# A change to a kernel

A Trainium2 kernel in raw Bass. Each change is traced through the code before it is run; then its result is given, and at the end why.

## The inputs

From the reference program:

~~~python
kernel_name = 'mk_xattn_ffn_d1_seqx_r8_81d914'
~~~

The reference program's inputs, by name, type and shape:

~~~text
x: float32 [8, 56, 128]
ctx_1024: float32 [8, 1500, 128]
mask_BxS_ik0: int32 [8, 56]
L0_xattn_Wq: float32 [128, 1024]
L0_xattn_Wkv: float32 [128, 2048]
L0_xattn_Wout: float32 [1024, 128]
L0_xattn_bout: float32 [128]
L0_ffn_w1: float32 [8, 128, 512]
L0_ffn_b1: float32 [8, 512]
L0_ffn_w2: float32 [8, 512, 128]
L0_ffn_b2: float32 [8, 128]
~~~

## The kernel

This version passes the check below. Parts that the changes do not touch are left out, as marked.

~~~python
from contextlib import ExitStack
import concourse.bass as bass
from concourse import mybir
F32 = mybir.dt.float32
F32R = mybir.dt.float32r
I32 = mybir.dt.int32
ALU = mybir.AluOpType
ACT = mybir.ActivationFunctionType
AX = mybir.AxisListType
HEADS = 16
DIM_HEAD = 64
SCALE = DIM_HEAD ** -0.5
MASK_NEG = 1000000.0
LN_EPS = 1e-5
GELU_CUBIC = 0.044715
GELU_SLOPE = 2.0 * (2.0 / 3.141592653589793) ** 0.5
P = 128
class Batch:
    def __init__(self, i, off):
        self.i, self.off, self.parity = i, off, off % 2
    def at(self, c, k):
        if self.i is None:
            return c * self.off + k
        return self.i * (2 * c) + (c * self.off + k)
    def later(self, n):
        return Batch(self.i, self.off + n)
    def pick(self, t):
        return t[:, self.off, :] if self.i is None else t[:, bass.ds(self.at(1, 0), 1), :].rearrange("p a q -> p (a q)")
class Tally:
    def __init__(self, per_round, rounds):
        self.per_round, self.rounds, self.n, self.i, self.start = per_round, rounds, 0, None, 0
    def enter(self, i):
        self.i, self.start = i, self.n
    def leave(self):
        assert self.n - self.start == self.per_round, (self.n - self.start, self.per_round)
        self.i, self.n = None, self.start + self.per_round * self.rounds
    def value(self, n=None):
        n = self.n if n is None else n
        return n if self.i is None else self.i * self.per_round + n
    def add(self):
        self.n += 1
        return self.value()
def wait(eng, sem, value):
    if not isinstance(value, int) or value > 0:
        eng.wait_ge(sem, value)
def xattn_ffn(nc, x_pairs, ctx, ctx_t, mask_q, wq_t, wk_t, wv_t, w_out, b_out, w1, b1_t, w2, b2, out):
    B, N, D = out.shape
    M = ctx.shape[1]
    E, _, FF = w1.shape
    TM = 12
    MT = M // TM
    Q = HEADS * N
    QT = Q // P
    CH = Q // 2
    KM = 3
    MC = M // KM
    PAIRS = B // 2
    ROUNDS = PAIRS - 1
    FT = FF // P
    HP = HEADS // 2
    TOK = 64
    RING = 3
    assert D == P and MT * TM == M and QT * P == Q and MC * KM == M and E == B and TM % RING == 0
    CTXT_LO_AT, QK_LO_AT, CTX_LO_AT = [2, 6, 7], [2, 3], [7, 8, 9]
    REFINE_AT, ATT_N_AT, CTX_HI_AT, Z_AT = (3, 3), (4, 3), (3, 2), (6, 2)
    QK_HI_AT = (0, 0)
    CTXT_HI_AT = [(0, 1), (0, 2), (1, 0)]
    MAX_AT = [
# ... lines 69 to 73 left out
    SUM_AT, Y_AT, ZT_AT, HID_AT, OUT_AT = (3, 0), (5, 2), (7, 2), (8, 1), (11, 2)
    SUM_DRAINED = (3, 2)
    FOLD_AT = [(3, 0), (3, 1), (3, 2), (4, 0)]
    SHIFT_AT = (0, 1)
    SEEDED = TM - 2
    assert all(len(m) == QT * KM and SHIFT_AT < m[0] for m in MAX_AT)
    FIRST_JOBS = 2 + 2 * QT * KM + 2 + 4
    ROUND_JOBS = 2 * (QT * KM + 2 + 2) + 4
    with ExitStack() as stack:
        def sb(name, shape, dt=F32):
            return stack.enter_context(nc.sbuf_tensor(name, shape, dt))
        def sem(name):
            return stack.enter_context(nc.semaphore(name))
        ctx_raw = sb("ctx_raw", [P, TM, D])
        ctxt_raw = sb("ctxt_raw", [P, M])
        ctx_hi = sb("ctx_hi", [P, 2, TM, D], F32R)
        ctx_lo = sb("ctx_lo", [P, 2, TM, D], F32R)
        ctxt_hi = sb("ctxt_hi", [P, 2, M], F32R)
        ctxt_lo = sb("ctxt_lo", [P, 2, M], F32R)
        qk = sb("qk", [P, B, Q])
        qk_hi = sb("qk_hi", [P, 2, Q], F32R)
        qk_lo = sb("qk_lo", [P, 2, Q], F32R)
        ex = sb("ex", [P, RING, Q])
        ex_hi = sb("ex_hi", [P, RING, Q], F32R)
        ex_lo = sb("ex_lo", [P, RING, Q], F32R)
        ex_sum = sb("ex_sum", [P, 2, Q])
        shift_diag = sb("shift_diag", [P, QT, P], F32R)
        shift_row = sb("shift_row", [P, Q])
# ... lines 102 to 140 left out
        ps_s = stack.enter_context(nc.psum_tensor("ps_s", [P, 2, 2, 512], F32))
        ps_a = stack.enter_context(nc.psum_tensor("ps_a", [P, 2, 512], F32))
        ps_x = stack.enter_context(nc.psum_tensor("ps_x", [P, 2, 512], F32))
        x_in, wvo_in, small_in = sem("x_in"), sem("wvo_in"), sem("small_in")
        wqk_in = [sem("wqk_in_first_half"), sem("wqk_in_second_half")]
        ctxt_in, ctx_in, ffn_in, out_stored = sem("ctxt_in"), sem("ctx_in"), sem("ffn_in"), sem("out_stored")
        const_step, ident_ready = sem("const_step"), sem("ident_ready")
        fold_filled, fold_drained = sem("fold_filled"), sem("fold_drained")
        later_filled, later_drained = sem("later_filled"), sem("later_drained")
        xn_ready, qk_filled, qk_drained = sem("xn_ready"), sem("qk_filled"), sem("qk_drained")
        ctxt_hi_ready, ctxt_lo_ready = sem("ctxt_hi_ready"), sem("ctxt_lo_ready")
        ctx_hi_ready, ctx_lo_ready = sem("ctx_hi_ready"), sem("ctx_lo_ready")
        qk_hi_ready, qk_lo_ready = sem("qk_hi_ready"), sem("qk_lo_ready")
        shift_ready, seeded = sem("shift_ready"), sem("seeded")
        scores_ready, ex_ready, ex_hi_ready, ex_lo_ready = sem("scores_ready"), sem("ex_ready"), sem("ex_hi_ready"), sem("ex_lo_ready")
        ex_summed, pv_done, att_ready = sem("ex_summed"), sem("pv_done"), sem("att_ready")
        job_ready, job_free = sem("job_ready"), sem("job_free")
        inv_ready, att_n_ready = sem("inv_ready"), sem("att_n_ready")
# ... lines 159 to 162 left out
        block = stack.enter_context(nc.Block())
        def half(t):
            return t.rearrange("p (c q) -> p c q", c=2)
        def folded_heads(w, n):
            return w[:, :, :].rearrange("p (j r) d -> p r j d", r=2)[:, n % 2, 4 * (n // 2):4 * (n // 2) + 4, :]
        def tokens_of(first, end):
            return xn_t[:, first:end, :].rearrange("p i (e n) -> p (i e) n", e=2)[:, :, 0:N]
        def later_bank(h):
            return ps_a[:, h % 2, 0:(B - 2) * N].rearrange("p (b n) -> p b n", n=N)
        def new_jobs():
            return Tally(ROUND_JOBS, ROUNDS)
        @block.sync
        def _(sp):
            sp.dma_start(x_tok[:, :, :], x_pairs).then_inc(x_in, 16)
            for half_in, j in zip(wqk_in, (0, HP // 2)):
                for w, w_t in enumerate((wq_t, wk_t)):
                    sp.dma_start(wqk_raw[:, w, j:j + HP // 2], w_t[:, j:j + HP // 2]).then_inc(half_in, 16)
            def load_batch(b):
                n = b.at(1, 0)
                wait(sp, ctxt_lo_ready, b.at(KM, 0))
                sp.dma_start(ctxt_raw[:, :], ctx_t[bass.ds(n, 1), :, :].rearrange("a d m -> d (a m)")).then_inc(ctxt_in, 16)
                wait(sp, ctx_lo_ready, b.at(KM, 0))
                sp.dma_start(ctx_raw[0:MT, :, :], ctx[bass.ds(n, 1), :, :].rearrange("a (t p) d -> p (a t) d", t=TM)).then_inc(ctx_in, 16)
            def load_experts(i):
                sp.dma_start(w1_sb[:, :, :], w1[bass.ds(i * 2, 2), :, :].rearrange("e d f -> d e f")).then_inc(ffn_in, 16)
                for e in range(2):
                    sp.dma_start(w2_sb[:, e, :, :], w2[bass.ds(i * 2 + e, 1), :, :].rearrange("a (t p) d -> p (a t) d", p=P)).then_inc(ffn_in, 16)
            def store_batch(i, e):
                sp.dma_start(out[bass.ds(i * 2 + e, 1), :, :].rearrange("a n d -> (a n) d"),
                             out_sb[TOK * e:TOK * e + N, :]).then_inc(out_stored, 16)
            def store_pair(i, drained):
                sp.wait_ge(job_free, drained)
                for e in range(2):
                    store_batch(i, e)
                sp.wait_ge(out_stored, i * 32 + 32)
            load_batch(Batch(None, 0))
            sp.dma_start(mask_sb[:, :], mask_q).then_inc(small_in, 16)
            sp.dma_start(b1_sb[:, :], b1_t).then_inc(small_in, 16)
            sp.dma_start(b2_sb[:, :, :], b2).then_inc(small_in, 16)
            sp.dma_start(bout_sb[:, :], b_out).then_inc(small_in, 16)
            sp.dma_start(wvo_raw[:, 0], wv_t).then_inc(wvo_in, 16)
            sp.dma_start(wvo_raw[:, 1], w_out).then_inc(wvo_in, 16)
            load_experts(0)
            load_batch(Batch(None, 1))
# ... lines 207 to 220 left out
        def _(pe):
            jobs = new_jobs()
            def job():
                wait(pe, job_free, jobs.value(jobs.n - 1))
                bank = jobs.n % 2
                jobs.add()
                return ps_x[:, bank, :]
            def fold(bank, raw, n):
                j0, r = 4 * (n // 2), n % 2
                for j in range(j0, j0 + 4):
                    mm = nc.tensor.matmul(bank[:, (j - j0) * P:(j - j0 + 1) * P],
                                          raw[64 * r:64 * r + 64, 0, j, :], raw[64 * r:64 * r + 64, 1, j, :],
                                          start=True, stop=True)
                return mm
            def fold_qk(n):
                wait(pe, fold_drained, n - 1)
                pe.wait_ge(wqk_in[n // 2], 32)
                fold(ps_a[:, n % 2, :], wqk_raw, n).then_inc(fold_filled, 1)
            def fold_vo_job(n):
                bank = job()
                if n == 0:
                    pe.wait_ge(wvo_in, 32)
                fold(bank, wvo_raw, n).then_inc(job_ready, 1)
            def queries(bank, j):
                for k in range(4):
                    mm = nc.tensor.matmul(bank[:, k * 2 * N:(k + 1) * 2 * N].rearrange("p (b n) -> p b n", n=N),
                                          w_qk[:, 4 * j + k, :], tokens_of(0, 1), start=True, stop=True)
                mm.then_inc(qk_filled, 1)
            def later_queries(h):
                wait(pe, later_drained, h - 1)
                nc.tensor.matmul(later_bank(h), w_qk[:, h, :], tokens_of(1, PAIRS), start=True, stop=True).then_inc(later_filled, 1)
            def scores(b, t, between):
                u = b.parity
                seed = t >= 2
                if seed:
                    pe.wait_ge(seeded, b.at(SEEDED, t - 1))
                else:
                    wait(pe, ex_hi_ready, b.at(TM, t - 1))
                if t == 0:
                    if b.i is None and b.off == 0:
                        pe.wait_ge(qk_drained, HEADS // 4)
                    pe.wait_ge(ctxt_lo_ready, b.at(KM, KM))
                    pe.wait_ge(qk_lo_ready, b.at(2, 2))
                rows = slice(t * MT, (t + 1) * MT)
# ... lines 265 to 272 left out
                if not seed:
                    pe.wait_ge(shift_ready, b.at(1, 1))
                    for c in range(2):
                        mm = shift_rows(dst[c], MT, c, start=False)
                mm.then_inc(scores_ready, 1)
            def shift_rows(dst, rows, c, start):
                diag = shift_diag[:, :, :].rearrange("p t q -> p (t q)")
                return nc.tensor.matmul(dst, ones_r[:, 0:rows], diag[:, c * CH:(c + 1) * CH], start=start, stop=True)
            def probs_ctx(b, t, between=None):
                u = b.parity
                pe.wait_ge(ex_lo_ready, b.at(TM, t + 1))
                if t == 0:
                    pe.wait_ge(ctx_lo_ready, b.at(KM, KM))
                    wait(pe, att_ready, b.at(1, 0))
                    if b.i is None and b.off == 0:
                        pe.wait_ge(later_drained, HEADS)
                terms = [(ctx_hi, ex_hi), (ctx_hi, ex_lo), (ctx_lo, ex_hi)]
                for n, (a, e) in enumerate(terms):
                    if n == 2 and between is not None:
                        between()
                    for c in range(2):
                        mm = nc.tensor.matmul(ps_a[:, c, 0:CH], a[0:MT, u, t, :], e[0:MT, t % RING, c * CH:(c + 1) * CH],
                                              start=(t == 0 and n == 0), stop=(t == TM - 1 and n == 2))
                mm.then_inc(pv_done, 1)
            def max_job(b, k, t):
                bank = job()
                u = b.parity
                nc.tensor.matmul(bank[:, 0:MC], qk_hi[:, u, t * P:(t + 1) * P], ctxt_hi[:, u, k * MC:(k + 1) * MC],
                                 start=True, stop=True).then_inc(job_ready, 1)
            def sum_jobs(b):
                pe.wait_ge(ex_summed, b.at(TM - 1, TM - 1))
                for c in range(2):
                    nc.tensor.matmul(job()[:, 0:CH], ones[0:MT, :], ex_sum[0:MT, b.parity, c * CH:(c + 1) * CH],
                                     start=True, stop=True).then_inc(job_ready, 1)
            def y_job(pair):
                bank = job()
                for h in range(HEADS):
                    if h == 0:
                        pe.wait_ge(att_n_ready, 1 + (pair.at_pair(1, 2) if pair.half is None else B - 1 + pair.half))
                    if h == HP and pair.half == 1:
                        pe.wait_ge(att_n_ready, 1 + B + 1)
                    mm = nc.tensor.matmul(bank[pair.tokens(), 0:D], att_n[:, h, pair.tokens()], w_vo[:, h, :],
                                          start=(h == 0), stop=(h == HEADS - 1))
                mm.then_inc(job_ready, 1)
            zt_drained = [None]
            def zt_job(pair):
                bank = job()
                pe.wait_ge(z_ready, pair.at_pair(1))
                tokens = pair.tokens()
                nc.tensor.transpose(bank[:, tokens], z[tokens, :], ident[tokens, tokens]).then_inc(job_ready, 1)
                zt_drained[0] = jobs.value()
            def hidden_job(pair):
                bank = job()
                pe.wait_ge(job_free, zt_drained[0])
                pe.wait_ge(ffn_in, pair.at_pair(1, 48))
                for e in pair.experts():
                    for f in range(FT):
                        g = e * FT + f
                        mm = nc.tensor.matmul(bank[:, g * TOK:(g + 1) * TOK], w1_sb[:, e, f * P:(f + 1) * P],
                                              z_t[:, e * TOK:(e + 1) * TOK], start=True, stop=True)
                mm.then_inc(job_ready, 1)
            def out_job(pair):
                bank = job()
                pe.wait_ge(gelu_ready, pair.at_pair(1))
                for e in pair.experts():
                    for f in range(FT):
                        mm = nc.tensor.matmul(bank[e * TOK:(e + 1) * TOK, 0:D], hid[:, e * FT + f, :], w2_sb[:, e, f, :],
                                              start=(f == 0), stop=(f == FT - 1))
                mm.then_inc(job_ready, 1)
            def iteration(b, prepare=True, pair=None):
                def jobs_at(at):
                    if at == SHIFT_AT:
                        for c in range(2):
                            shift_rows(job()[:, 0:CH], P, c, start=True).then_inc(job_ready, 1)
                    if b.off == 0 and at in FOLD_AT:
                        fold_vo_job(FOLD_AT.index(at))
                    if b.off > 0 and at == SUM_AT:
                        sum_jobs(b.later(-1))
                    if prepare and at in MAX_AT[b.parity]:
                        k, t = divmod(MAX_AT[b.parity].index(at), QT)
                        if t == 0:
                            pe.wait_ge(ctxt_hi_ready, b.later(1).at(KM, k + 1))
                        if (k, t) == (0, 0):
                            pe.wait_ge(qk_hi_ready, b.later(1).at(1, 0))
                        max_job(b.later(1), k, t)
                    if pair is not None:
                        for place, do in ((Y_AT, y_job), (ZT_AT, zt_job), (HID_AT, hidden_job), (OUT_AT, out_job)):
                            if at == place:
                                do(pair)
                for t in range(TM):
                    scores(b, t, lambda: jobs_at((t, 0)))
                    jobs_at((t, 1))
                    if t >= 2:
                        probs_ctx(b, t - 2, lambda: jobs_at((t, 2)))
                    elif b.off > 0:
                        probs_ctx(b.later(-1), TM - 2 + t, lambda: jobs_at((t, 2)))
                    else:
                        jobs_at((t, 2))
            def xnt_job(first, end, step):
                bank = job()
                pe.wait_ge(xn_ready, step)
                for i in range(first, end):
                    mm = nc.tensor.transpose(bank[:, (i - first) * P:(i - first + 1) * P], xn_tok[:, i, :], ident[:, :])
                mm.then_inc(job_ready, 1)
            def keep_clock(n):
                for _ in range(n):
                    nc.tensor.matmul(ps_s[:, 1, 1, 0:P], ones[:, :], ones[:, :], start=True, stop=True)
# ... lines 380 to 388 left out
            def next_max():
                nonlocal maxima
                t, k = divmod(maxima, KM)
                pe.wait_ge(qk_drained, -(-(t + 1) * P // (4 * N)))
                pe.wait_ge(ctxt_hi_ready, k + 1)
                max_job(first, k, t)
                maxima += 1
            def first_queries(j):
                if j % 2 == 0:
                    pe.wait_ge(fold_drained, j + 2)
                queries(ps_s[:, j // 2, j % 2, :], j)
# ... lines 400 to 435 left out
        def _(act):
            jobs = new_jobs()
            steps = Tally(2 * 2 + 1 + 1, ROUNDS)
            def exponentials(b, t):
                slot = t % RING
                src = ps_s[0:MT, t % 2, :, 0:CH]
                act.wait_ge(scores_ready, b.at(TM, t + 1))
                wait(act, ex_lo_ready, b.at(TM, t - RING + 1))
                wait(act, ex_summed, b.at(TM - 1, max(t - RING, 1)) if t >= RING else b.at(TM - 1, t - RING + 1))
                nc.scalar.activation(half(ex[0:MT, slot, :]), src, ACT.Exp, scale=SCALE).then_inc(ex_ready, 1)
                wait(act, pv_done, b.at(TM, t - RING + 1))
                nc.scalar.activation(half(ex_hi[0:MT, slot, :]), src, ACT.Exp, scale=SCALE).then_inc(ex_hi_ready, 1)
            def seed(b, t):
                act.wait_ge(ex_hi_ready, b.at(TM, t - 1))
                if t == 2:
                    act.wait_ge(job_free, jobs.value())
                nc.scalar.copy(ps_s[0:MT, t % 2, :, 0:CH], half(shift_row[0:MT, :])).then_inc(seeded, 1)
            def ctx_hi_chunk(b, k):
                act.wait_ge(ctx_in, b.at(16, 16))
                tiles = slice(k * TM // KM, (k + 1) * TM // KM)
                nc.scalar.copy(ctx_hi[0:MT, b.parity, tiles, :], ctx_raw[0:MT, tiles, :]).then_inc(ctx_hi_ready, 1)
            def att_out(b):
                act.wait_ge(pv_done, b.at(TM, TM))
                act.wait_ge(att_n_ready, b.at(1, 1))
                nc.scalar.copy(half(att[:, :]), ps_a[:, :, 0:CH]).then_inc(att_ready, 1)
            def inverse_sums(b):
                act.wait_ge(att_n_ready, b.at(1, 1))
                logs = []
                def logarithm(c):
                    n = jobs.n
                    jobs.add()
                    act.wait_ge(job_ready, jobs.value(n + 1))
                    nc.scalar.activation(log_sum[:, c * CH:(c + 1) * CH], ps_x[:, n % 2, 0:CH], ACT.Ln).then_inc(act_step, 1)
                    logs.append(steps.add())
                def inverse(c):
                    cols = slice(c * CH, (c + 1) * CH)
                    act.wait_ge(act_step, logs[c])
                    nc.scalar.activation(inv_sum[:, cols], log_sum[:, cols], ACT.Exp, scale=-1.0).then_inc(inv_ready, 1)
                logarithm(0)
                if b.off == B - 1:
# ... lines 476 to 481 left out
            def inverse_std(rows, first, end, value):
                act.wait_ge(var_ready, value)
                nc.scalar.activation(logv[rows, first:end], veps[rows, first:end], ACT.Ln).then_inc(act_step, 1)
                act.wait_ge(act_step, steps.add())
                nc.scalar.activation(rstd0[rows, first:end], logv[rows, first:end], ACT.Exp, scale=-0.5).then_inc(rstd_ready, 1)
            def gelu_exp(pair):
                act.wait_ge(gelu_in_ready, pair.at_pair(1))
                g = pair.tokens(2 * FT)
                nc.scalar.activation(hid_e[:, g, :], hid_u[:, g, :], ACT.Exp, scale=-GELU_SLOPE).then_inc(gelu_exp_ready, 1)
            def gelu_sigmoid(pair):
                act.wait_ge(gelu_capped, pair.at_pair(1))
                g = pair.tokens(2 * FT)
                nc.scalar.activation(hid_e[:, g, :], hid_u[:, g, :], ACT.Ln, bias=1.0).then_inc(act_step, 1)
                act.wait_ge(act_step, steps.add())
                nc.scalar.activation(hid_u[:, g, :], hid_e[:, g, :], ACT.Exp, scale=-1.0).then_inc(sigmoid_ready, 1)
            def iteration(b, prepare=True, pair=None):
                for t in range(TM):
                    if t == 0:
                        jobs.n += 2
                    if t == SUM_AT[0] and b.off > 0:
                        jobs.n += sum(at < SUM_AT for at in MAX_AT[b.parity]) if prepare else 0
                        inverse_sums(b.later(-1))
                        jobs.n += sum(at > SUM_AT for at in MAX_AT[b.parity]) if prepare else 0
                        jobs.n += 4 if pair is not None else 0
                    if pair is not None:
                        if t == Y_AT[0] + 1:
                            inverse_std(pair.tokens(), 0, 1, pair.at_pair(3))
                        if t == HID_AT[0] + 2:
                            gelu_exp(pair)
                        if t == HID_AT[0] + 3:
                            gelu_sigmoid(pair)
                    exponentials(b, t)
                    if t == 1 and b.off > 0:
                        att_out(b.later(-1))
                    if t + 2 < TM:
                        seed(b, t + 2)
            def drain_fold(n):
                act.wait_ge(fold_filled, n + 1)
                nc.scalar.copy(folded_heads(w_qk, n), ps_a[:, n % 2, :].rearrange("p (j d) -> p j d", d=P)).then_inc(fold_drained, 1)
            def drain_queries(j):
                act.wait_ge(qk_filled, j + 1)
                src = ps_s[:, j // 2, j % 2, 0:8 * N].rearrange("p (k e n) -> p k e n", k=4, e=2)
                cols = slice(j * 4 * N, (j + 1) * 4 * N)
                nc.scalar.copy(qk_hi[:, 0, cols].rearrange("p (k n) -> p k n", n=N), src[:, :, 0, :])
                nc.scalar.copy(qk[:, 0:2, cols].rearrange("p e (k n) -> p k e n", n=N), src).then_inc(qk_drained, 1)
            def drain_later_queries(h):
                act.wait_ge(later_filled, h + 1)
                nc.scalar.copy(qk[:, 2:B, h * N:(h + 1) * N], later_bank(h)).then_inc(later_drained, 1)
            nc.scalar.preload_act_table_set("natural_log_exp_and_others")
            inverse_std(slice(0, P), 0, 1, 1)
# ... lines 532 to 539 left out
            drain_queries(3)
            for h in range(HEADS):
                drain_later_queries(h)
                if h % 3 == 2 and h // 3 < KM:
                    ctx_hi_chunk(Batch(None, 0), h // 3)
            jobs.n = 2 + QT * KM
            iteration(Batch(None, 0))
            jobs.n = FIRST_JOBS
# ... lines 548 to 563 left out
        def _(dve):
# ... lines 565 to 567 left out
            def step(ins):
                ins.then_inc(vec_step, 1)
                dve.wait_ge(vec_step, steps.add())
            def filled():
                n = jobs.n
                dve.wait_ge(job_ready, jobs.value(n + 1))
                jobs.add()
                return ps_x[:, n % 2, :]
            def lo_part(b, t):
                slot = t % RING
                dve.wait_ge(ex_hi_ready, b.at(TM, t + 1))
                wait(dve, pv_done, b.at(TM, t - RING + 1))
                nc.vector.tensor_tensor(ex_lo[0:MT, slot, :], ex[0:MT, slot, :], ex_hi[0:MT, slot, :].bitcast(F32),
                                        ALU.subtract).then_inc(ex_lo_ready, 1)
            def max_part(k, t):
                nc.vector.tensor_reduce(chunk_max[:, k, t:t + 1], filled()[:, 0:MC], AX.X, ALU.max).then_inc(job_free, 1)
            def shifts(b):
                dve.wait_ge(job_free, jobs.value())
                step(nc.vector.tensor_reduce(row_max[:, 0, :], chunk_max[:, :, :].rearrange("p k t -> p t k"), AX.X, ALU.max))
                pen = negpen[:, b.off * QT:(b.off + 1) * QT] if b.i is None else negpen[:, bass.ds(b.at(QT, 0), QT)]
                step(nc.vector.scalar_tensor_tensor(out=row_max[:, 1, :], in0=row_max[:, 0, :], scalar=SCALE, in1=pen,
                                                    op0=ALU.mult, op1=ALU.add))
                step(nc.vector.scalar_tensor_tensor(out=row_max[:, 2, :], in0=row_max[:, 1, :], scalar=-1.0, in1=pen,
                                                    op0=ALU.mult, op1=ALU.add))
                nc.vector.tensor_tensor(shift_diag[:, :, :],
                                        ident8[:, :].unsqueeze(1).to_broadcast([P, QT, P]),
                                        row_max[:, 2, :].unsqueeze(2).to_broadcast([P, QT, P]), ALU.mult).then_inc(shift_ready, 1)
            def ctxt_hi_chunk(b, k):
                dve.wait_ge(ctxt_in, b.at(16, 16))
                nc.vector.tensor_copy(ctxt_hi[:, b.parity, k * MC:(k + 1) * MC], ctxt_raw[:, k * MC:(k + 1) * MC]).then_inc(ctxt_hi_ready, 1)
            def ctx_hi_chunk(b, k):
                dve.wait_ge(ctx_in, b.at(16, 16))
                tiles = slice(k * TM // KM, (k + 1) * TM // KM)
                nc.vector.tensor_copy(ctx_hi[0:MT, b.parity, tiles, :], ctx_raw[0:MT, tiles, :]).then_inc(ctx_hi_ready, 1)
            def qk_hi_part(b):
                wait(dve, scores_ready, b.at(TM, -TM))
                nc.vector.tensor_copy(qk_hi[:, b.parity, :], b.pick(qk)).then_inc(qk_hi_ready, 1)
            def drain_sum(b, c):
                bank = filled()
                cols = slice(c * CH, (c + 1) * CH)
                dve.wait_ge(inv_ready, b.at(2, c + 1))
                nc.vector.tensor_tensor(log_sum[:, cols], bank[:, 0:CH], inv_sum[:, cols], ALU.mult).then_inc(job_free, 1)
                drained[0] = jobs.value()
            def refine_inverse(first=0, end=HEADS):
                cols = slice(first * N, end * N)
                dve.wait_ge(job_free, drained[0])
                step(nc.vector.scalar_tensor_tensor(out=inv_sum[:, cols], in0=log_sum[:, cols], scalar=2.0, in1=inv_sum[:, cols],
                                                    op0=ALU.subtract, op1=ALU.mult, reverse0=True))
            def normalise_att(b, first=0, end=HEADS):
                cols = slice(first * N, end * N)
                dve.wait_ge(att_ready, b.at(1, 1))
                nc.vector.tensor_tensor(att_n[:, first:end, TOK * b.parity:TOK * b.parity + N],
                                        att[:, cols].rearrange("p (h n) -> p h n", n=N),
                                        inv_sum[:, cols].rearrange("p (h n) -> p h n", n=N), ALU.mult).then_inc(att_n_ready, 1)
            def refine_rstd(rows, first, end, value):
                c = slice(first, end)
                dve.wait_ge(rstd_ready, value)
                step(nc.vector.tensor_tensor(corr[rows, c], veps[rows, c], rstd0[rows, c], ALU.mult))
                step(nc.vector.tensor_tensor(rstd[rows, c], corr[rows, c], rstd0[rows, c], ALU.mult))
                step(nc.vector.tensor_scalar(corr[rows, c], rstd[rows, c], -0.5, 1.5, ALU.mult, ALU.add))
                step(nc.vector.tensor_tensor(rstd[rows, c], corr[rows, c], rstd0[rows, c], ALU.mult))
            def residual(pair):
                r = pair.tokens()
                bank = filled()
                nc.vector.tensor_tensor(x1[r, :], bank[r, 0:D], pair.pick(x_tok)[r], ALU.add).then_inc(job_free, 1)
                dve.wait_ge(job_free, jobs.value())
                step(nc.vector.bn_stats(stats[r, 0, :], x1[r, :]))
                nc.vector.tensor_tensor(x2[r, :], x1[r, :], pair.pick(b2_sb)[r], ALU.add)
                step(nc.vector.bn_aggr(meanvar[r, 0, :], stats[r, 0, :]))
                nc.vector.tensor_scalar(veps[r, 0:1], meanvar[r, 0, 1:2], LN_EPS, None, ALU.add).then_inc(var_ready, 1)
            def normalise(pair):
                r = pair.tokens()
                refine_rstd(r, 0, 1, pair.at_pair(3))
                nc.vector.tensor_scalar(z[r, :], x1[r, :], meanvar[r, 0, 0:1], rstd[r, 0:1], ALU.subtract, ALU.mult).then_inc(z_ready, 1)
            def z_transposed(pair):
                r = pair.tokens()
                nc.vector.tensor_copy(z_t[:, r], filled()[:, r]).then_inc(job_free, 1)
            def hidden(pair):
                bank = filled().rearrange("p (g n) -> p g n", n=TOK)
                n = 2 * FT
                g = pair.tokens(n)
                b1 = b1_sb[:, pair.off * n:(pair.off + 1) * n] if pair.i is None else b1_sb[:, bass.ds(pair.i * n, n)]
                nc.vector.tensor_tensor(hid[:, g, :], bank[:, g, :], b1.unsqueeze(2).to_broadcast([P, n, TOK])[:, g, :],
                                        ALU.add).then_inc(job_free, 1)
                dve.wait_ge(job_free, jobs.value())
                step(nc.vector.scalar_tensor_tensor(out=hid_e[:, g, :], in0=hid[:, g, :], scalar=GELU_CUBIC, in1=hid[:, g, :],
                                                    op0=ALU.mult, op1=ALU.mult))
                nc.vector.scalar_tensor_tensor(out=hid_u[:, g, :], in0=hid_e[:, g, :], scalar=1.0, in1=hid[:, g, :],
                                               op0=ALU.add, op1=ALU.mult).then_inc(gelu_in_ready, 1)
            def gelu_cap(pair):
                dve.wait_ge(gelu_exp_ready, pair.at_pair(1))
                g = pair.tokens(2 * FT)
                nc.vector.tensor_scalar(hid_u[:, g, :], hid_e[:, g, :], 2.0 ** 63, None, ALU.min).then_inc(gelu_capped, 1)
            def gelu(pair):
                dve.wait_ge(sigmoid_ready, pair.at_pair(1))
                g = pair.tokens(2 * FT)
                nc.vector.tensor_tensor(hid[:, g, :], hid[:, g, :], hid_u[:, g, :], ALU.mult).then_inc(gelu_ready, 1)
            def output(pair):
                r = pair.tokens()
                nc.vector.tensor_tensor(out_sb[r, :], filled()[r, 0:D], x2[r, :], ALU.add).then_inc(job_free, 1)
            def folded(n):
                nc.vector.tensor_copy(folded_heads(w_vo, n), filled().rearrange("p (j d) -> p j d", d=P)).then_inc(job_free, 1)
            def xn_transposed(first, end):
                nc.vector.tensor_copy(xn_t[:, first:end, :].rearrange("p i n -> p (i n)"),
                                      filled()[:, 0:(end - first) * P]).then_inc(job_free, 1)
            def iteration(b, prepare=True, pair=None):
                def drain(at):
                    if at == SHIFT_AT:
                        wait(dve, seeded, b.at(SEEDED, 0))
                        for c in range(2):
                            nc.vector.tensor_copy(shift_row[:, c * CH:(c + 1) * CH], filled()[:, 0:CH]).then_inc(job_free, 1)
                    if b.off == 0 and at in FOLD_AT:
                        folded(FOLD_AT.index(at))
                    if b.off > 0 and at == SUM_DRAINED:
                        for c in range(2):
                            drain_sum(b.later(-1), c)
                    if prepare and at in MAX_AT[b.parity]:
                        max_part(*divmod(MAX_AT[b.parity].index(at), QT))
                    if pair is not None:
                        if at == Y_AT:
                            residual(pair)
                        if at == ZT_AT:
                            z_transposed(pair)
                        if at == HID_AT:
                            hidden(pair)
                        if at == OUT_AT:
                            output(pair)
                def between(at):
                    if prepare and at == QK_HI_AT:
                        qk_hi_part(b.later(1))
                    if prepare and at in CTXT_HI_AT:
                        ctxt_hi_chunk(b.later(1), CTXT_HI_AT.index(at))
                    if b.off > 0 and at == REFINE_AT:
                        refine_inverse()
                    if b.off > 0 and at == ATT_N_AT:
                        normalise_att(b.later(-1))
                    if prepare and at == CTX_HI_AT:
                        for k in range(KM):
                            ctx_hi_chunk(b.later(1), k)
                    if pair is not None and at == Z_AT:
                        normalise(pair)
                    if pair is not None and at == (HID_AT[0] + 2, 1):
                        gelu_cap(pair)
                    if pair is not None and at == (HID_AT[0] + 3, 1):
                        gelu(pair)
                    if prepare and at == (TM - 1, 1):
                        shifts(b.later(1))
                for t in range(TM):
                    drain((t, 0))
                    between((t, 0))
                    if t > 0:
                        lo_part(b, t - 1)
                    elif b.off > 0:
                        lo_part(b.later(-1), TM - 1)
                    between((t, 1))
                    drain((t, 1))
                    between((t, 2))
                    drain((t, 2))
                    between((t, 3))
            def statistics(first, end):
                for i in range(first, end):
                    nc.vector.bn_stats(stats[:, i, :], x_tok[:, i, :]).then_inc(vec_step, 1)
                    steps.add()
                dve.wait_ge(vec_step, steps.value())
                for i in range(first, end):
                    nc.vector.bn_aggr(meanvar[:, i, :], stats[:, i, :]).then_inc(vec_step, 1)
                    steps.add()
                dve.wait_ge(vec_step, steps.value())
                nc.vector.tensor_scalar(veps[:, first:end], meanvar[:, first:end, 1], LN_EPS, None, ALU.add).then_inc(var_ready, 1)
            def norm_x(first, end, value):
                refine_rstd(slice(0, P), first, end, value)
                for i in range(first, end):
                    ins = nc.vector.tensor_scalar(xn_tok[:, i, :], x_tok[:, i, :], meanvar[:, i, 0:1], rstd[:, i:i + 1],
                                                  ALU.subtract, ALU.mult)
                ins.then_inc(xn_ready, 1)
# ... lines 743 to 764 left out
            iteration(Batch(None, 0))
            dve.wait_ge(att_n_ready, 1)
            with dve.Fori(0, ROUNDS) as i:
                jobs.enter(i)
# ... lines 769 to 772 left out
            steps.leave()
            last = Batch(None, B - 1)
            iteration(last, prepare=False, pair=Pair(None, ROUNDS, half=0))
            lo_part(last, TM - 1)
            for c in range(2):
                drain_sum(last, c)
                refine_inverse(c * HP, (c + 1) * HP)
# ... lines 780 to 789 left out
        def _(pool):
            def add_tile(b, t):
                pool.wait_ge(ex_ready, b.at(TM, t + 1))
                dst = ex_sum[0:MT, b.parity, :]
                left = ex[0:MT, 0, :] if t == 1 else dst
                if t > 1:
                    pool.wait_ge(ex_summed, b.at(TM - 1, t - 1))
                nc.gpsimd.tensor_tensor(dst, left, ex[0:MT, t % RING, :], ALU.add).then_inc(ex_summed, 1)
            def qk_lo_chunk(b, c):
                if b.i is None and b.off == 0:
                    pool.wait_ge(qk_drained, 2 * (c + 1))
                else:
                    pool.wait_ge(qk_hi_ready, b.at(1, 0))
                cols = slice(c * CH, (c + 1) * CH)
                nc.gpsimd.tensor_tensor(qk_lo[:, b.parity, cols], b.pick(qk)[:, cols], qk_hi[:, b.parity, cols].bitcast(F32),
                                        ALU.subtract).then_inc(qk_lo_ready, 1)
            def ctxt_lo_chunk(b, k):
                pool.wait_ge(ctxt_hi_ready, b.at(KM, k + 1))
                cols = slice(k * MC, (k + 1) * MC)
                nc.gpsimd.tensor_tensor(ctxt_lo[:, b.parity, cols], ctxt_raw[:, cols], ctxt_hi[:, b.parity, cols].bitcast(F32),
                                        ALU.subtract).then_inc(ctxt_lo_ready, 1)
            def ctx_lo_chunk(b, k):
                pool.wait_ge(ctx_hi_ready, b.at(KM, k + 1))
                tiles = slice(k * TM // KM, (k + 1) * TM // KM)
                nc.gpsimd.tensor_tensor(ctx_lo[0:MT, b.parity, tiles, :], ctx_raw[0:MT, tiles, :],
                                        ctx_hi[0:MT, b.parity, tiles, :].bitcast(F32), ALU.subtract).then_inc(ctx_lo_ready, 1)
            def iteration(b, prepare=True):
                for t in range(TM):
                    if t > 0:
                        add_tile(b, t)
                    if b.off == 0 and t == FOLD_AT[-1][0] + 2:
                        pool.wait_ge(job_free, FIRST_JOBS - sum(at > FOLD_AT[-1] for at in MAX_AT[0]))
                        nc.gpsimd.memset(att_n[:, :, :], 0.0).then_inc(att_n_ready, 1)
                    if prepare and t in QK_LO_AT:
                        qk_lo_chunk(b.later(1), QK_LO_AT.index(t))
                    if prepare and t in CTXT_LO_AT:
                        ctxt_lo_chunk(b.later(1), CTXT_LO_AT.index(t))
                    if prepare and t in CTX_LO_AT:
                        ctx_lo_chunk(b.later(1), CTX_LO_AT.index(t))
            nc.gpsimd.memset(ident[:, :], 0.0).then_inc(const_step, 1)
            pool.wait_ge(const_step, 1)
            nc.gpsimd.affine_select(out=ident[:, :], in_=ident[:, :], compare_op=ALU.not_equal, fill=1.0, base=0,
                                    pattern=[[-1, P]], channel_multiplier=1).then_inc(ident_ready, 1)
            for k in range(KM):
                ctxt_lo_chunk(Batch(None, 0), k)
            for c in range(2):
                qk_lo_chunk(Batch(None, 0), c)
            for k in range(KM):
                ctx_lo_chunk(Batch(None, 0), k)
            iteration(Batch(None, 0))
            with pool.Fori(0, ROUNDS) as i:
                iteration(Batch(i, 1))
                iteration(Batch(i, 2))
            iteration(Batch(None, B - 1), prepare=False)
class Pair:
    def __init__(self, i, off=0, half=None):
        self.i, self.off, self.half = i, off, half
    def at_pair(self, k, c=1):
        later = 1 if self.half == 1 and c == 1 else 0
        return c * (self.off + k) + later if self.i is None else self.i * c + c * (self.off + k)
    def pick(self, t):
        return t[:, self.off, :] if self.i is None else t[:, bass.ds(self.i + self.off, 1), :].rearrange("p a d -> p (a d)")
    def tokens(self, width=P):
        return slice(0, width) if self.half is None else slice(self.half * width // 2, (self.half + 1) * width // 2)
    def experts(self):
        return (0, 1) if self.half is None else (self.half,)
def kernel(x, ctx_1024, mask_BxS_ik0, L0_xattn_Wq, L0_xattn_Wkv, L0_xattn_Wout, L0_xattn_bout,
# ... lines 857 to 860 left out
    x, ctx, mask, wq, wkv, wout, bout, w1, b1, w2, b2 = (
        np.asarray(a) for a in (x, ctx_1024, mask_BxS_ik0, L0_xattn_Wq, L0_xattn_Wkv, L0_xattn_Wout, L0_xattn_bout,
                                L0_ffn_w1, L0_ffn_b1, L0_ffn_w2, L0_ffn_b2))
    B, N, D = x.shape
# ... lines 865 to 867 left out
    mask_q = np.tile(mask, (1, HEADS)).reshape(B, -1, P).transpose(2, 0, 1).reshape(P, -1)
# ... lines 869 to 882 left out
    args = [nc.dram_tensor(k, a.shape, mybir.dt.from_np(a.dtype), kind="ExternalInput").ap() for k, a in arrays.items()]
    out = nc.dram_tensor("out_y", (B, N, D), F32, kind="ExternalOutput").ap()
# ... lines 885 to 888 left out
~~~

## The check

Each version is built for the chip and then run in the instruction-level simulator with its race detector on. The run must end, and the outputs must be finite and agree with the reference within bounds. A version can fail by a data race, a semaphore race, a deadlock, NaN or inf, wrong values, a read of memory that it has not written, or a refusal by the build. The simulator fills memory that was never written with NaN and refuses most reads of bytes that still belong to an earlier tile.

## Change 1, to the kernel above

~~~diff
--- before.py
+++ after.py
@@ -59,10 +59,10 @@
     FT = FF // P
     HP = HEADS // 2
     TOK = 64
-    RING = 3
+    RING = 6
     assert D == P and MT * TM == M and QT * P == Q and MC * KM == M and E == B and TM % RING == 0
-    CTXT_LO_AT, QK_LO_AT, CTX_LO_AT = [2, 6, 7], [2, 3], [7, 8, 9]
-    REFINE_AT, ATT_N_AT, CTX_HI_AT, Z_AT = (3, 3), (4, 3), (3, 2), (6, 2)
+    CTXT_LO_AT, QK_LO_AT = [2, 6, 7], [2, 3]
+    REFINE_AT, ATT_N_AT, Z_AT = (3, 3), (4, 3), (6, 2)
     QK_HI_AT = (0, 0)
     CTXT_HI_AT = [(0, 1), (0, 2), (1, 0)]
     MAX_AT = [
@@ -84,18 +84,14 @@
             return stack.enter_context(nc.sbuf_tensor(name, shape, dt))
         def sem(name):
             return stack.enter_context(nc.semaphore(name))
-        ctx_raw = sb("ctx_raw", [P, TM, D])
+        ctx_sb = sb("ctx_sb", [P, 2, TM, D])
         ctxt_raw = sb("ctxt_raw", [P, M])
-        ctx_hi = sb("ctx_hi", [P, 2, TM, D], F32R)
-        ctx_lo = sb("ctx_lo", [P, 2, TM, D], F32R)
         ctxt_hi = sb("ctxt_hi", [P, 2, M], F32R)
         ctxt_lo = sb("ctxt_lo", [P, 2, M], F32R)
         qk = sb("qk", [P, B, Q])
         qk_hi = sb("qk_hi", [P, 2, Q], F32R)
         qk_lo = sb("qk_lo", [P, 2, Q], F32R)
         ex = sb("ex", [P, RING, Q])
-        ex_hi = sb("ex_hi", [P, RING, Q], F32R)
-        ex_lo = sb("ex_lo", [P, RING, Q], F32R)
         ex_sum = sb("ex_sum", [P, 2, Q])
         shift_diag = sb("shift_diag", [P, QT, P], F32R)
         shift_row = sb("shift_row", [P, Q])
@@ -149,10 +145,9 @@
         later_filled, later_drained = sem("later_filled"), sem("later_drained")
         xn_ready, qk_filled, qk_drained = sem("xn_ready"), sem("qk_filled"), sem("qk_drained")
         ctxt_hi_ready, ctxt_lo_ready = sem("ctxt_hi_ready"), sem("ctxt_lo_ready")
-        ctx_hi_ready, ctx_lo_ready = sem("ctx_hi_ready"), sem("ctx_lo_ready")
         qk_hi_ready, qk_lo_ready = sem("qk_hi_ready"), sem("qk_lo_ready")
         shift_ready, seeded = sem("shift_ready"), sem("seeded")
-        scores_ready, ex_ready, ex_hi_ready, ex_lo_ready = sem("scores_ready"), sem("ex_ready"), sem("ex_hi_ready"), sem("ex_lo_ready")
+        scores_ready, ex_ready = sem("scores_ready"), sem("ex_ready")
         ex_summed, pv_done, att_ready = sem("ex_summed"), sem("pv_done"), sem("att_ready")
         job_ready, job_free = sem("job_ready"), sem("job_free")
         inv_ready, att_n_ready = sem("inv_ready"), sem("att_n_ready")
@@ -181,8 +176,8 @@
                 n = b.at(1, 0)
                 wait(sp, ctxt_lo_ready, b.at(KM, 0))
                 sp.dma_start(ctxt_raw[:, :], ctx_t[bass.ds(n, 1), :, :].rearrange("a d m -> d (a m)")).then_inc(ctxt_in, 16)
-                wait(sp, ctx_lo_ready, b.at(KM, 0))
-                sp.dma_start(ctx_raw[0:MT, :, :], ctx[bass.ds(n, 1), :, :].rearrange("a (t p) d -> p (a t) d", t=TM)).then_inc(ctx_in, 16)
+                wait(sp, pv_done, b.at(TM, -TM))
+                sp.dma_start(ctx_sb[0:MT, b.parity, :, :], ctx[bass.ds(n, 1), :, :].rearrange("a (t p) d -> p (a t) d", t=TM)).then_inc(ctx_in, 16)
             def load_experts(i):
                 sp.dma_start(w1_sb[:, :, :], w1[bass.ds(i * 2, 2), :, :].rearrange("e d f -> d e f")).then_inc(ffn_in, 16)
                 for e in range(2):
@@ -255,7 +250,7 @@
                 if seed:
                     pe.wait_ge(seeded, b.at(SEEDED, t - 1))
                 else:
-                    wait(pe, ex_hi_ready, b.at(TM, t - 1))
+                    wait(pe, ex_ready, b.at(TM, t - 1))
                 if t == 0:
                     if b.i is None and b.off == 0:
                         pe.wait_ge(qk_drained, HEADS // 4)
@@ -280,19 +275,17 @@
                 return nc.tensor.matmul(dst, ones_r[:, 0:rows], diag[:, c * CH:(c + 1) * CH], start=start, stop=True)
             def probs_ctx(b, t, between=None):
                 u = b.parity
-                pe.wait_ge(ex_lo_ready, b.at(TM, t + 1))
+                pe.wait_ge(ex_ready, b.at(TM, t + 1))
                 if t == 0:
-                    pe.wait_ge(ctx_lo_ready, b.at(KM, KM))
+                    pe.wait_ge(ctx_in, b.at(16, 16))
                     wait(pe, att_ready, b.at(1, 0))
                     if b.i is None and b.off == 0:
                         pe.wait_ge(later_drained, HEADS)
-                terms = [(ctx_hi, ex_hi), (ctx_hi, ex_lo), (ctx_lo, ex_hi)]
-                for n, (a, e) in enumerate(terms):
-                    if n == 2 and between is not None:
+                for c in range(2):
+                    if c == 1 and between is not None:
                         between()
-                    for c in range(2):
-                        mm = nc.tensor.matmul(ps_a[:, c, 0:CH], a[0:MT, u, t, :], e[0:MT, t % RING, c * CH:(c + 1) * CH],
-                                              start=(t == 0 and n == 0), stop=(t == TM - 1 and n == 2))
+                    mm = nc.tensor.matmul(ps_a[:, c, 0:CH], ctx_sb[0:MT, u, t, :], ex[0:MT, t % RING, c * CH:(c + 1) * CH],
+                                          start=(t == 0), stop=(t == TM - 1))
                 mm.then_inc(pv_done, 1)
             def max_job(b, k, t):
                 bank = job()
@@ -440,20 +433,14 @@
                 slot = t % RING
                 src = ps_s[0:MT, t % 2, :, 0:CH]
                 act.wait_ge(scores_ready, b.at(TM, t + 1))
-                wait(act, ex_lo_ready, b.at(TM, t - RING + 1))
+                wait(act, pv_done, b.at(TM, t - RING + 1))
                 wait(act, ex_summed, b.at(TM - 1, max(t - RING, 1)) if t >= RING else b.at(TM - 1, t - RING + 1))
                 nc.scalar.activation(half(ex[0:MT, slot, :]), src, ACT.Exp, scale=SCALE).then_inc(ex_ready, 1)
-                wait(act, pv_done, b.at(TM, t - RING + 1))
-                nc.scalar.activation(half(ex_hi[0:MT, slot, :]), src, ACT.Exp, scale=SCALE).then_inc(ex_hi_ready, 1)
             def seed(b, t):
-                act.wait_ge(ex_hi_ready, b.at(TM, t - 1))
+                act.wait_ge(ex_ready, b.at(TM, t - 1))
                 if t == 2:
                     act.wait_ge(job_free, jobs.value())
                 nc.scalar.copy(ps_s[0:MT, t % 2, :, 0:CH], half(shift_row[0:MT, :])).then_inc(seeded, 1)
-            def ctx_hi_chunk(b, k):
-                act.wait_ge(ctx_in, b.at(16, 16))
-                tiles = slice(k * TM // KM, (k + 1) * TM // KM)
-                nc.scalar.copy(ctx_hi[0:MT, b.parity, tiles, :], ctx_raw[0:MT, tiles, :]).then_inc(ctx_hi_ready, 1)
             def att_out(b):
                 act.wait_ge(pv_done, b.at(TM, TM))
                 act.wait_ge(att_n_ready, b.at(1, 1))
@@ -540,8 +527,6 @@
             drain_queries(3)
             for h in range(HEADS):
                 drain_later_queries(h)
-                if h % 3 == 2 and h // 3 < KM:
-                    ctx_hi_chunk(Batch(None, 0), h // 3)
             jobs.n = 2 + QT * KM
             iteration(Batch(None, 0))
             jobs.n = FIRST_JOBS
@@ -573,12 +558,6 @@
                 dve.wait_ge(job_ready, jobs.value(n + 1))
                 jobs.add()
                 return ps_x[:, n % 2, :]
-            def lo_part(b, t):
-                slot = t % RING
-                dve.wait_ge(ex_hi_ready, b.at(TM, t + 1))
-                wait(dve, pv_done, b.at(TM, t - RING + 1))
-                nc.vector.tensor_tensor(ex_lo[0:MT, slot, :], ex[0:MT, slot, :], ex_hi[0:MT, slot, :].bitcast(F32),
-                                        ALU.subtract).then_inc(ex_lo_ready, 1)
             def max_part(k, t):
                 nc.vector.tensor_reduce(chunk_max[:, k, t:t + 1], filled()[:, 0:MC], AX.X, ALU.max).then_inc(job_free, 1)
             def shifts(b):
@@ -595,10 +574,6 @@
             def ctxt_hi_chunk(b, k):
                 dve.wait_ge(ctxt_in, b.at(16, 16))
                 nc.vector.tensor_copy(ctxt_hi[:, b.parity, k * MC:(k + 1) * MC], ctxt_raw[:, k * MC:(k + 1) * MC]).then_inc(ctxt_hi_ready, 1)
-            def ctx_hi_chunk(b, k):
-                dve.wait_ge(ctx_in, b.at(16, 16))
-                tiles = slice(k * TM // KM, (k + 1) * TM // KM)
-                nc.vector.tensor_copy(ctx_hi[0:MT, b.parity, tiles, :], ctx_raw[0:MT, tiles, :]).then_inc(ctx_hi_ready, 1)
             def qk_hi_part(b):
                 wait(dve, scores_ready, b.at(TM, -TM))
                 nc.vector.tensor_copy(qk_hi[:, b.parity, :], b.pick(qk)).then_inc(qk_hi_ready, 1)
@@ -701,9 +676,6 @@
                         refine_inverse()
                     if b.off > 0 and at == ATT_N_AT:
                         normalise_att(b.later(-1))
-                    if prepare and at == CTX_HI_AT:
-                        for k in range(KM):
-                            ctx_hi_chunk(b.later(1), k)
                     if pair is not None and at == Z_AT:
                         normalise(pair)
                     if pair is not None and at == (HID_AT[0] + 2, 1):
@@ -715,10 +687,6 @@
                 for t in range(TM):
                     drain((t, 0))
                     between((t, 0))
-                    if t > 0:
-                        lo_part(b, t - 1)
-                    elif b.off > 0:
-                        lo_part(b.later(-1), TM - 1)
                     between((t, 1))
                     drain((t, 1))
                     between((t, 2))
@@ -773,7 +741,6 @@
             steps.leave()
             last = Batch(None, B - 1)
             iteration(last, prepare=False, pair=Pair(None, ROUNDS, half=0))
-            lo_part(last, TM - 1)
             for c in range(2):
                 drain_sum(last, c)
                 refine_inverse(c * HP, (c + 1) * HP)
@@ -808,11 +775,6 @@
                 cols = slice(k * MC, (k + 1) * MC)
                 nc.gpsimd.tensor_tensor(ctxt_lo[:, b.parity, cols], ctxt_raw[:, cols], ctxt_hi[:, b.parity, cols].bitcast(F32),
                                         ALU.subtract).then_inc(ctxt_lo_ready, 1)
-            def ctx_lo_chunk(b, k):
-                pool.wait_ge(ctx_hi_ready, b.at(KM, k + 1))
-                tiles = slice(k * TM // KM, (k + 1) * TM // KM)
-                nc.gpsimd.tensor_tensor(ctx_lo[0:MT, b.parity, tiles, :], ctx_raw[0:MT, tiles, :],
-                                        ctx_hi[0:MT, b.parity, tiles, :].bitcast(F32), ALU.subtract).then_inc(ctx_lo_ready, 1)
             def iteration(b, prepare=True):
                 for t in range(TM):
                     if t > 0:
@@ -824,8 +786,6 @@
                         qk_lo_chunk(b.later(1), QK_LO_AT.index(t))
                     if prepare and t in CTXT_LO_AT:
                         ctxt_lo_chunk(b.later(1), CTXT_LO_AT.index(t))
-                    if prepare and t in CTX_LO_AT:
-                        ctx_lo_chunk(b.later(1), CTX_LO_AT.index(t))
             nc.gpsimd.memset(ident[:, :], 0.0).then_inc(const_step, 1)
             pool.wait_ge(const_step, 1)
             nc.gpsimd.affine_select(out=ident[:, :], in_=ident[:, :], compare_op=ALU.not_equal, fill=1.0, base=0,
@@ -834,8 +794,6 @@
                 ctxt_lo_chunk(Batch(None, 0), k)
             for c in range(2):
                 qk_lo_chunk(Batch(None, 0), c)
-            for k in range(KM):
-                ctx_lo_chunk(Batch(None, 0), k)
             iteration(Batch(None, 0))
             with pool.Fori(0, ROUNDS) as i:
                 iteration(Batch(i, 1))
~~~

### Trace

1. Hunks in order.
   - `RING` 3→6; `CTX_LO_AT` and `CTX_HI_AT` dropped.
   - Buffers: `ctx_raw`, `ctx_hi`, `ctx_lo`, `ex_hi`, `ex_lo` go; `ctx_sb` [P, 2, TM, D] F32 arrives; `ex` gets six slots.
   - Semaphores `ctx_hi_ready`, `ctx_lo_ready`, `ex_hi_ready`, `ex_lo_ready` go.
   - `load_batch`: the ctx DMA waits on `pv_done`, writes `ctx_sb[.., b.parity, ..]`, still increments `ctx_in`.
   - `scores`: unseeded tiles wait on `ex_ready`.
   - `probs_ctx`: waits on `ex_ready` and `ctx_in`; one F32 matmul per bank of `ps_a`.
   - `exponentials`: a single Exp, gated by `pv_done` and `ex_summed`. `seed` waits on `ex_ready`.
   - The ScalarE, VectorE and Pool hi/lo helpers and their calls go.

2. Space and operands. `ctx_sb` is 2·12·128·4 = 12 KiB per partition; the three ctx buffers removed held 6+12+12 = 30 KiB. `ex` grows by three slots while `ex_hi` and `ex_lo` give back six. SBUF use shrinks. Both operands of the new matmul are F32, as are `ones` and `ex_sum` as used by `sum_jobs`, and the output goes to PSUM. The output spans CH columns in one bank: the destination slice `ps_a[:, c, 0:CH]` lies within 512 fp32. `TM % RING` is 12 % 6 = 0, so the assert holds.

3. Is an `ex` slot overwritten before PE has read it? Tile t replaces tile t−6. The guard is `wait(act, pv_done, b.at(TM, t - RING + 1))`. Batch 0, t=6: value 1, so tile 0 is consumed. Batch 1, t=0: 12−5 = 7, so batch 0's tiles 0..6 are done, and tile 6 was in slot 0. Batch 1, t=11: 12+6 = 18, so tile 5 is done, and it was in slot 5. That count closes it.

4. And Pool's reads? `add_tile` increments 11 times a batch. At t=6 the value is max(0,1) = 1, the add that reads slots 0 and 1. At t=11 it is 5, covering tile 5. For batch 1, t=0, `b.at(TM - 1, t - RING + 1)` is 11−5 = 6, the add of tile 6. At t=5 it is 11, the last add. Closed by the `ex_summed` wait.

5. Is a `ps_s` bank reused too early? Only one Exp now reads it. `scores` at t=0 of batch 1 waits for `ex_ready` ≥ 11, so tile 10 has been read; at t=1 for 12, tile 11. `seed` at t=2 of batch 0 waits for 1, tile 0. Each value names the last reader of that bank.

6. `ps_a`: `start=(t == 0)` occurs once per bank per batch, with c=0 and c=1 in separate banks. Jobs issued by `between()` write `ps_x`. Tile 0 of the next batch waits for `att_ready`, and `att_out` waits for `pv_done` ≥ `b.at(TM, TM)`. The accumulation holds together.

7. Which orderings did the removed `lo_part` lend VectorE? `qk_hi_part` has its own `wait(dve, scores_ready, b.at(TM, -TM))`, called for the batch after b, so batch b−1's scores have finished. `ctxt_hi_chunk` follows it on the same queue and overwrites that same parity. `shifts` rewrites `shift_diag` after draining jobs issued later than `scores(b, 1)`, such as those at (3, 0); the Trainium skill's TensorE page says matmuls complete in program order. None of these needed `lo_part`.

8. Is `ctx_sb` overwritten while still read? `load_batch(b)` waits `b.at(TM, -TM)`: 0 for batch 1, 12 for batch 2, 24 for batch 3. Batch 2 reuses parity 0 after batch 0's twelve tiles. The destination is safe. Could the new wait hang SP? Batch b's load needs `pv_done` of batch b−2, reached in iteration b−1 at t=1, before its first use in iteration b at t=2. The SP loop body is left out, but the event depends on nothing that this load supplies.

9. Next, who tells PE that the right DMA landed? PE waits `pe.wait_ge(ctx_in, b.at(16, 16))`: 16 for batch 0, 32 for batch 1. In the old code, the load of batch 1 waited for `ctx_lo_ready` ≥ 3, which came after `ctx_hi_ready`, which came after `ctx_in` ≥ 16. So one load at a time was in flight on `ctx_in`. Does the new code retain such a chain?

10. SP issues ctxt(0), ctx(0), the small loads, the wvo loads and experts. Then in `load_batch(Batch(None, 1))` it waits `ctxt_lo_ready` ≥ 3. That chain is `ctxt_in` ≥ 16, `ctxt_hi_chunk`, `ctxt_lo_chunk`: it proves ctxt(0) landed and says nothing of ctx(0). The second wait is `wait(sp, pv_done, b.at(TM, -TM))` with value 12−12 = 0, and the helper emits nothing for an integer 0. So ctx(1) is issued with no wait on ctx(0).

11. Does queue order supply it? No: ctx(0) precedes ctx(1) on the SP queue, but the Trainium skill's DMA page says completion is not FIFO per issuing engine. It also says two in-flight DMAs sharing a semaphore can fill each other's count, because each is a sum of per-engine increments. So `ctx_in` ≥ 16 can be met partly by increments of ctx(1).

12. Does a later line close it? PE's other waits at batch 0, t=0 are `ex_ready` ≥ 1, `later_drained` and, in `scores`, `ctxt_lo_ready`, `qk_lo_ready` and `qk_drained`. None depends on `ctx_in`. The only printed consumer of `ctx_in` is now that PE wait. The shape recurs in steady state: ctx(2) is issued after `pv_done` ≥ 12, and of `ctx_in` those twelve tiles needed only ≥ 16, so ctx(1)'s increments were not waited for.

13. How would that appear? Nothing depends on actual delay: the program lacks an order between ctx(1)'s increments and the wait for 16. An ordering-based detector sees it on any schedule. The ambiguous count is on the semaphore itself. NaN from unlanded bytes is unlikely.

14. Weighing: ring counts, PSUM reuse and space close. Left-out parts (`inverse_sums`, the SP loop, PE's tail, the rest of `scores`) were not judged and are not needed. The forecast is a semaphore race on `ctx_in`: two ctx loads in flight on one semaphore, with PE's wait for 16 satisfiable by either. A data race on `ctx_sb` ranks second, wrong values or NaN well behind.

Verdict before the run: it fails with a semaphore race (chance of passing: 10 in 100).

### Result

The version failed with a semaphore race.

~~~text
SemaphoreRace: PE (I-391) waits for semaphore $106 ctx_in >= 16, which can be met by SP (I-58) (incremented it to 16) and also by SP (I-70) (incremented it to 32): on hardware the wait may pass after either.
~~~

## Trying a fix

Steps 9 to 12 found this: I-391 is PE's wait for `ctx_in` >= 16, and I-58 and I-70 are the loads of batches 0 and 1. A wait on SP for all earlier loads, before each ctx load, orders every later increment, at one shared place.

~~~diff
--- before.py
+++ after.py
@@ -178,4 +178,5 @@
                 sp.dma_start(ctxt_raw[:, :], ctx_t[bass.ds(n, 1), :, :].rearrange("a d m -> d (a m)")).then_inc(ctxt_in, 16)
                 wait(sp, pv_done, b.at(TM, -TM))
+                wait(sp, ctx_in, b.at(16, 0))
                 sp.dma_start(ctx_sb[0:MT, b.parity, :, :], ctx[bass.ds(n, 1), :, :].rearrange("a (t p) d -> p (a t) d", t=TM)).then_inc(ctx_in, 16)
             def load_experts(i):
~~~

The added value is 0 for batch 0, 16 for batch 1 and 32 for batch 2, so each load's increments follow those that PE's wait counts, inside the loop too. The wait depends only on DMAs already issued, so it adds no deadlock. No space or count changes. The main risk is a second race, hidden so far, where a removed VectorE wait on `ctx_in` ordered something against the left-out SP loop. Chance of passing: 85 in 100.

The patched version passed the check.

The run confirms that the printed check finds no race, deadlock or wrong value in the patched version, which was not run on a chip. The patch cures the fault. It gives up the overlap of successive ctx loads, which the kernel before the change did not have either, and it holds later SP work behind the wait. The same line could stand before the `pv_done` wait. The forecast's "inside the loop too" rests on left-out lines.

## Why change 1 failed

The deciding rule is in the Trainium skill's DMA page: two in-flight DMAs on one semaphore can fill each other's count, and stale reads were observed on trn2. Before the change, `wait(sp, ctx_lo_ready, b.at(KM, 0))` was 3 for batch 1, a value reached only after ctx(0) had landed and been converted.

The trace in hindsight. The forecast was right. Step 10 decided it, with steps 9, 11 and 12 adding the lost chain and the sole printed consumer. Recounted: 3 for the old `ctx_lo_ready` guard, 18 and 7 for `pv_done`, 6 and 11 for `ex_summed`, 11 and 12 for `ex_ready` all stand.

The last line of step 1 is too broad: only the hi/lo helpers of `ctx` and `ex` go, while `ctxt_hi_chunk`, `ctxt_lo_chunk`, `qk_hi_part` and `qk_lo_chunk` stay.

The list of PE waits in step 12 is incomplete: `scores` at t=0 also waits for `shift_ready` ≥ 1, and the printed `shifts` that raises it does not wait on `ctx_in`.

Step 7 does not need the left-out entries of `MAX_AT`: `FOLD_AT` supplies a (3, 0) job for batch 0 and `SUM_AT` supplies them for the later batches. Step 2 leans on the dtype of `ones`, not printed. The pass of the patched version settles for the check the space, slot and `ps_a` doubts of steps 2 to 6. Of the `ctx_sb` race ranked second, the check reports none in the patched version.

To carry over. When a change replaces the wait before a DMA that reuses a semaphore, evaluate the new wait for the first loads and for the later ones. For each consumer's wait that does not count the new DMA, check that the new increments are ordered after that wait or after the increments it counts. A wait that protects the destination slot need not give that order.
